# A change to a kernel

A Trainium2 kernel in raw Bass. Each change is traced through the code before it is run; then its result is given, and at the end why.

## The inputs

From the reference program:

~~~python
kernel_name = 'mk_flamingo_gated_d1_seqx_r4_717db2'
~~~

The reference program's inputs, by name, type and shape:

~~~text
x: float32 [4, 1024, 256]
ctx_1024: float32 [4, 64, 256]
g_xattn: float32 [1]
g_ffn: float32 [1]
L0_xattn_w_qs: float32 [16, 256, 64]
L0_xattn_w_ks: float32 [16, 256, 64]
L0_xattn_w_vs: float32 [16, 256, 64]
L0_xattn_w_proj: float32 [256, 1024]
L0_xattn_b_proj: float32 [256]
L0_ffn_gate_w: float32 [8, 256]
L0_ffn_w1: float32 [8, 256, 1024]
L0_ffn_w2: float32 [8, 1024, 256]
~~~

## The kernel

This version passes the check below. Parts that the changes do not touch are left out, as marked.

~~~python
from contextlib import ExitStack
import numpy as np
import concourse.bass as bass
from concourse import mybir
F32 = mybir.dt.float32
F16 = mybir.dt.float16
U32 = mybir.dt.uint32
I32 = mybir.dt.int32
ACT = mybir.ActivationFunctionType
ALU = mybir.AluOpType
AX = mybir.AxisListType
P = 128
B, L, D = 4, 1024, 256
M, H, DK = 64, 16, 64
E, F = 8, 1024
T = B * L
KD = D // P
NP = H // 2
TG = 4
G = TG * P
NG = T // G
GB = L // G
NS = NG * NP
FC = F // P
EPS = 1e-5
WS = 64.0
PS = 64.0
REGION = T + P
ROW = D + 2
NB = (2 * T + E * (P - 1)) // P
HELD = 1
BIG = 3.0e38
WN = 2 * KD * F
LAST = 5
WC = 8
def after(eng, sem, count):
    if isinstance(count, int) and count <= 0:
        return
    eng.wait_ge(sem, count)
def build(nc, x, ctxt, g_xattn, g_ffn, wq, wk, wv, wproj, bproj, gate, w1, w2, out):
    dram = dict(
        x=x, ctxt=ctxt, g_xattn=g_xattn, g_ffn=g_ffn, wq=wq, wk=wk, wv=wv, wproj=wproj, bproj=bproj, gate=gate, w1=w1, w2=w2,
        out=out,
        records=nc.dram_tensor("records", (E * REGION + P, ROW), F32, kind="Internal").ap(),
        w_split=nc.dram_tensor("w_split", (E, P, 2, WN), F16, kind="Internal").ap(),
    )
    with ExitStack() as keep:
        def sb(name, shape, dt):
            return keep.enter_context(nc.sbuf_tensor(name, shape, dt))
# ... lines 50 to 58 left out
def attention(nc, ctx, dram, ident, table, weights):
# ... lines 60 to 62 left out
    def sb(name, shape, dt):
        return ctx.enter_context(nc.sbuf_tensor(name, shape, dt))
    def psum(name, shape):
        return ctx.enter_context(nc.psum_tensor(name, shape, F32))
    def sem(name):
        return ctx.enter_context(nc.semaphore(name))
# ... lines 69 to 75 left out
    before = sb("before", [P, P], F16)
# ... lines 77 to 139 left out
    pj_ps = psum("pj_ps", [P, TG, D])
    job_ps = psum("job_ps", [P, G])
    gain_in, gate_in, bias_in, ctx_in, wk_in, wv_in, wq_in, wp_in = (sem(n) for n in (
        "gain_in", "gate_in", "bias_in", "ctx_in", "wk_in", "wv_in", "wq_in", "wp_in"))
# ... lines 144 to 146 left out
    xres_in = [sem(f"xres_in{i}") for i in range(2)]
    records_in = [sem(f"records_in{i}") for i in range(2)]
    pads_in, x1_stored = sem("pads_in"), sem("x1_stored")
    base_set, consts_set, k_zeroed, v_zeroed, wk_laid, setup_ops, tanh_done = (sem(n) for n in (
# ... lines 151 to 153 left out
    k_mm, k_hi, k_lo, v_mm, v_hi, v_lo = (sem(n) for n in ("k_mm", "k_hi", "k_lo", "v_mm", "v_hi", "v_lo"))
    ln1_ops, ln1_rstd, ln1_shift, xn_done, xt_tp, xt_hi, xt_lo = (sem(n) for n in ("ln1_ops", "ln1_rstd", "ln1_shift", "xn_done", "xt_tp", "xt_hi", "xt_lo"))
    q_mm, q_sb, q_hi, q_lo, s_mm, s_max, s_sub, e_x, pt_mm, e_hi, e_lo = (sem(n) for n in (
        "q_mm", "q_sb", "q_hi", "q_lo", "s_mm", "s_max", "s_sub", "e_x", "pt_mm", "e_hi", "e_lo"))
    e_sum, e_inv, p_nrm, ot_mm, r_mul, r_hi, r_lo, pj_mm = (sem(n) for n in (
        "e_sum", "e_inv", "p_nrm", "ot_mm", "r_mul", "r_hi", "r_lo", "pj_mm"))
    x1_done, ln2_ops, ln2_rstd, ln2_shift, ln2_done, rec_done, x2_tp, x2_copied = (sem(n) for n in (
        "x1_done", "ln2_ops", "ln2_rstd", "ln2_shift", "ln2_done", "rec_done", "x2_tp", "x2_copied"))
    lg_mm, lg_read, top_done, ed_done, m_done, pos_mm, pos_read, slots_done, route_ops = (sem(n) for n in (
        "lg_mm", "lg_read", "top_done", "ed_done", "m_done", "pos_mm", "pos_read", "slots_done", "route_ops"))
    split_hi, split_lo, pad_slots, table_ops = (sem(n) for n in ("split_hi", "split_lo", "pad_slots", "table_ops"))
    CONSTS = 12
    ROUTE = 17
    def pair_no(g, p):
        return g * NP + p
    def known(g, least):
        return not isinstance(g, int) or g >= least
    def has_next(g):
        return not isinstance(g, int) or g < NG - 1
    def at(ap, i, pattern, **sizes):
        return ap[i] if isinstance(i, int) else ap[bass.ds(i, 1)].rearrange(pattern, **sizes)
    def pieces(g, p):
        if isinstance(g, int) and g == 0:
            return range(2 * (p - 4), 2 * (p - 4) + 2) if p >= 4 else ()
        return (p,)
    def d_chunk(a, k):
        return a.rearrange("p (n k) -> p k n", k=KD)[:, k]
    def rows_by_head(w):
        return w.rearrange("h (p k) j -> p h (k j)", k=KD)
    def by_head(w_sb):
        return w_sb.rearrange("p (h n) -> p h n", h=H)
    def w_chunk(w_sb, k, first, n):
        return w_sb.rearrange("p (h k j) -> p k h j", h=H, k=KD)[:, k, first:first + n, :]
    def heads_of(wq, k, half):
        return wq[:, k, half * H * DK // 2:(half + 1) * H * DK // 2].rearrange("p (h j) -> p h j", j=DK)
    block = ctx.enter_context(nc.Block())
    @block.sync
    def _(sp):
# ... lines 192 to 195 left out
        def load_w1(e):
            after(sp, split_lo, WC * e - WC // 2)
            sp.dma_start(stage[:, 0:WN // 2].rearrange("p (k f) -> p k f", k=KD),
                         at(dram["w1"], e, "o d f -> (o d) f").rearrange("(k p) f -> p k f", p=P)).then_inc(stage_in[0], 16)
        def load_w2(e):
            after(sp, split_lo, WC * e)
            sp.dma_start(stage[:, WN // 2:WN].rearrange("p (c d) -> p c d", c=FC),
                         at(dram["w2"], e, "o f d -> (o f) d").rearrange("(c p) d -> p c d", p=P)).then_inc(stage_in[1], 16)
        def load_residual(g, par):
            if known(g, 2):
                sp.wait_ge(x1_stored, 16 * (g - 1))
                sp.wait_ge(rec_done, g - 1)
            sp.dma_start(xres[:, par], at(x_groups, g, "o p t d -> (o p) t d")).then_inc(xres_in[par], 16)
        def load_x(g, par):
            sp.wait_ge(xn_done, g - 1)
            sp.dma_start(xin[:, par], at(x_groups, g, "o p t d -> (o p) t d")).then_inc(x_in[par], 16)
        def store_x1(g, par):
            sp.wait_ge(x1_done, g + 1)
            sp.dma_start(at(out_groups, g, "o p t d -> (o p) t d"), xres[:, par]).then_inc(x1_stored, 16)
# ... lines 215 to 220 left out
        def group(g, par):
            load_residual(g, par)
            if not isinstance(g, int) or g + 2 < NG:
                load_x(g + 2, par)
            if known(g, 1):
                store_x1(g - 1, 1 - par)
            if known(g, HELD):
                store_split(g, 0)
            if has_next(g):
                load_w1(g + 1)
            if known(g, HELD):
                store_split(g, 1)
            if has_next(g):
                load_w2(g + 1)
        load_w1(0)
# ... lines 236 to 245 left out
        for e in range(E):
            first = sp.value_load(pad_first[0:1, e:e + 1], min_val=0, max_val=E * REGION)
            sp.dma_start(records[bass.ds(first, P), :], pad_rec[:, :]).then_inc(pads_in, 16)
        sp.wait_ge(pads_in, 16 * E)
        sp.wait_ge(x1_stored, 16 * NG)
# ... lines 251 to 253 left out
    def _(pe):
        pe.wait_ge(consts_set, 1)
        def x_transpose(g, k, bank):
            pe.wait_ge(xn_done, g + 1)
            for t in range(TG):
                last = nc.tensor.transpose(bank[:, t * P:(t + 1) * P], d_chunk(xn[:, t, :], k), ident[:, :])
            last.then_inc(xt_tp, 1)
        pe.wait_ge(ctx_in, 16)
        for k in range(KD):
# ... lines 263 to 282 left out
        def project_k(p):
# ... lines 284 to 290 left out
            for k in range(KD):
                last = nc.tensor.matmul(job_ps[:, 0:B * M], wk_cols[:, k, p * P:(p + 1) * P], ctx_t[:, k, :, 0, :],
                                        start=(k == 0), stop=(k == KD - 1))
            last.then_inc(k_mm, 1)
        def project_v(b):
            pe.wait_ge(wv_in, 16)
            for half in range(2):
                after(pe, v_lo, 2 * b + half - 1)
                for k in range(KD):
                    last = nc.tensor.matmul(pj_ps[:, 2 * half:2 * half + 2, :].rearrange("p a d -> p (a d)"),
                                            ctx_t[:, k, b, :, :].rearrange("p c m -> p (c m)"),
                                            w_chunk(wv_sb, k, half * H // 2, H // 2), start=(k == 0), stop=(k == KD - 1))
                last.then_inc(v_mm, 1)
# ... lines 304 to 315 left out
        def scores(b, n, p):
# ... lines 317 to 320 left out
            for t in range(TG):
                for i, (qt, kt) in enumerate(((q_h, kb_h), (q_h, kb_l), (q_l, kb_h))):
                    last = nc.tensor.matmul(s_ps[:, t].rearrange("p h m -> p (h m)"), qt[:, p % 2, t * P:(t + 1) * P],
                                            kt[:, b, p, :] if isinstance(b, int)
                                            else kt[:, bass.ds(b, 1), p, :].rearrange("p o m -> p (o m)"),
                                            start=(i == 0), stop=(i == 2))
            last.then_inc(s_mm, 1)
        def transpose_probs(n, p):
            pe.wait_ge(p_nrm, n + 1)
            after(pe, e_lo, n)
            for t in range(TG):
                last = nc.tensor.transpose(pt_ps[:, t * P:(t + 1) * P], pn[:, p % 2, t, :], ident[:, :])
            last.then_inc(pt_mm, 1)
        def probs_v(b, n, p):
            pe.wait_ge(e_lo, n + 1)
            if isinstance(n, int) and n == 0:
                pe.wait_ge(v_lo, 2)
                pe.wait_ge(wp_lo, 4)
            after(pe, r_mul, n)
            for i, (vt, et) in enumerate(((vb_h, e_h), (vb_h, e_l), (vb_l, e_h))):
                last = nc.tensor.matmul(ot_ps[:, :], vt[:, b, p].rearrange("p h w -> p (h w)") if isinstance(b, int)
                                        else vt[:, bass.ds(b, 1), p].rearrange("p o h w -> p (o h w)"),
                                        et[:, p % 2, :], start=(i == 0), stop=(i == 2))
            last.then_inc(ot_mm, 1)
        def project_out(g, n, p):
            pe.wait_ge(r_lo, n + 1)
            if isinstance(n, int) and n == 0:
                pe.wait_ge(v_lo, 2 * B)
                pe.wait_ge(bias_hi, 2)
                pe.wait_ge(consts_set, CONSTS)
            if p == 0:
                after(pe, x1_done, g)
            for t in range(TG):
                for i, (rt, wt) in enumerate(((r_h, wp_h), (r_h, wp_l), (r_l, wp_h))):
                    last = nc.tensor.matmul(pj_ps[:, t, :], rt[:, p % 2, t * P:(t + 1) * P], wt[:, p, :],
                                            start=(p == 0 and i == 0 and t % 2 == 0), stop=False, skip_group_check=True)
                if p == NP - 1:
                    for i in range(2):
                        last = nc.tensor.matmul(pj_ps[:, t, :], ones[0:1, :], bias_rows[0:1, i, :],
                                                start=False, stop=(i == 1), skip_group_check=True)
            last.then_inc(pj_mm, 1)
        def x2_transpose(g, par, k):
            pe.wait_ge(ln2_done, g + 1)
            for t in range(TG):
                last = nc.tensor.transpose(job_ps[:, t * P:(t + 1) * P], rec[:, par, 0, t, k * P:(k + 1) * P], ident[:, :])
            last.then_inc(x2_tp, 1)
        def logits(g):
            pe.wait_ge(x2_copied, 2 * g + 2)
            for t in range(TG):
                for k in range(KD):
                    last = nc.tensor.matmul(job_ps[:, t * E:(t + 1) * E], x2t[:, k, t * P:(t + 1) * P], gate_t[:, k, :],
                                            start=(k == 0), stop=(k == KD - 1))
            last.then_inc(lg_mm, 1)
        def positions(g, count=False):
            pe.wait_ge(m_done, g + 1)
            for t in range(TG):
                o = job_ps[:, t * E:(t + 1) * E]
                nc.tensor.matmul(o, ones[:, :], seen_h[:, :], start=True, stop=False)
                for v in range(t):
                    nc.tensor.matmul(o, ones[:, :], mboth[:, v, :], start=False, stop=False)
                last = nc.tensor.matmul(o, before[:, :], mboth[:, t, :], start=False, stop=True)
            if count:
                o = job_ps[:, TG * E:(TG + 1) * E]
                nc.tensor.matmul(o, ones[:, :], seen_h[:, :], start=True, stop=False)
                for v in range(TG):
                    last = nc.tensor.matmul(o, ones[:, :], mboth[:, v, :], start=False, stop=(v == TG - 1))
            last.then_inc(pos_mm, 1)
        def small_job(g, k, p):
            if p == 0 and known(g, 2):
                x2_transpose(g - 2, k, 0)
            if p == 1 and known(g, 2):
                pe.wait_ge(x2_copied, 2 * g - 3)
                x2_transpose(g - 2, k, 1)
            if p == 2 and known(g, 2):
                logits(g - 2)
            if p == 3 and known(g, 2):
                positions(g - 2)
            if p == 4 and has_next(g):
                if known(g, 2):
                    pe.wait_ge(pos_read, g - 1)
                elif g == 0:
                    pe.wait_ge(k_lo, p + 1)
                x_transpose(g + 1, 0, job_ps)
            if p == 5 and has_next(g):
                pe.wait_ge(xt_lo, 2 * g + 3)
                if isinstance(g, int) and g == 0:
                    pe.wait_ge(k_lo, p + 1)
                x_transpose(g + 1, 1, job_ps)
        def step(b, g, k, p, pairs_back=LAST):
            n = pair_no(g, p)
            def back(lag):
                if p >= lag:
                    return b, g, p - lag
                return (b if k else b - 1), g - 1, p - lag + NP
            project_q(g, p, k)
            if isinstance(g, int) and g == 0:
                project_k(p)
            if pairs_back >= 1:
                scores(back(1)[0], n - 1, back(1)[2])
            if pairs_back >= 3:
                transpose_probs(n - 3, back(3)[2])
            if isinstance(g, int) and g == 0 and p < 4:
                transpose_wp(p)
            if isinstance(g, int) and g == 0 and 1 <= p <= B:
                project_v(p - 1)
            if pairs_back >= 4:
                probs_v(back(4)[0], n - 4, back(4)[2])
            small_job(g, k, p)
            if pairs_back >= 5:
                project_out(back(5)[1], n - 5, back(5)[2])
        for k in range(GB):
            for p in range(NP):
                step(0, k, k, p, pairs_back=min(LAST, k * NP + p))
        with pe.Fori(1, B - 1) as b:
            for k in range(GB):
                for p in range(NP):
                    step(b, b * GB + k, k, p)
        for k in range(GB):
            for p in range(NP):
                step(B - 1, NG - GB + k, k, p)
        for p in range(LAST):
            n = NS + p
            if p < 1:
                scores(B - 1, n - 1, NP + p - 1)
            if p < 3:
                transpose_probs(n - 3, NP + p - 3)
            if p < 4:
                probs_v(B - 1, n - 4, NP + p - 4)
            if p == 0:
                pe.wait_ge(pos_read, NG - 2)
                x2_transpose(NG - 2, 0, 0)
            if p == 1:
                pe.wait_ge(x2_copied, 2 * NG - 3)
                x2_transpose(NG - 2, 0, 1)
            if p == 2:
                logits(NG - 2)
            if p == 3:
                positions(NG - 2)
            project_out(NG - 1, n - 5, NP + p - 5)
        pe.wait_ge(pos_read, NG - 1)
        for k in range(KD):
            after(pe, x2_copied, 2 * NG - 2 + k)
            x2_transpose(NG - 1, 1, k)
        logits(NG - 1)
        positions(NG - 1, count=True)
    @block.scalar
    def _(act):
        act.dma_start(by_head(wq_sb), rows_by_head(dram["wq"])).then_inc(wq_in, 16)
        act.dma_start(gate_sb[:, :], dram["gate"]).then_inc(gate_in, 16)
        act.dma_start(tanhs[:, 0:1], dram["g_xattn"].partition_broadcast(P)).then_inc(gain_in, 16)
        act.dma_start(tanhs[:, 1:2], dram["g_ffn"].partition_broadcast(P)).then_inc(gain_in, 16)
        act.dma_start(bias_sb[:, :], dram["bproj"].rearrange("(o d) -> o d", o=1)).then_inc(bias_in, 16)
        act.dma_start(wp_sb, dram["wproj"].rearrange("(c p) n -> p c n", p=P)).then_inc(wp_in, 16)
        act.dma_start(by_head(wv_sb), rows_by_head(dram["wv"])).then_inc(wv_in, 16)
        def ln1_apply(g, par):
            act.wait_ge(ln1_shift, g + 1)
            after(act, xt_tp, 2 * g)
            for t in range(TG):
                last = nc.scalar.activation(xn[:, t, :], xin[:, par, t, :], ACT.Identity, bias=shift[:, 0, t:t + 1], scale=rstd[:, 0, t:t + 1])
            last.then_inc(xn_done, 1)
        def split_x(g, par, k, bank):
            act.wait_ge(xt_tp, 2 * g + k + 1)
            if known(g, 2):
                act.wait_ge(q_mm, pair_no(g - 2, NP))
            nc.scalar.copy(xt_h[:, par, k, :], bank[:, :]).then_inc(xt_hi, 1)
        def split_wq(half):
            for k in range(KD):
                last = nc.scalar.mul(heads_of(wq_h, k, half), w_chunk(wq_sb, k, half * H // 2, H // 2), WS)
            last.then_inc(wq_hi, 1)
        act.wait_ge(ctx_tp, 1)
        for c in range(2):
            nc.scalar.copy(ctx_t[:, :, :, c, :], s_ps[:].rearrange("p t h m -> p (t h m)").rearrange(
                "p (k b m) -> p k b m", k=KD, b=B)).then_inc(ctx_copied, 1)
        ln1_apply(0, 0)
        act.wait_ge(wq_in, 16)
        split_wq(0)
        for k in range(KD):
            split_x(0, 0, k, q_ps[k])
        split_wq(1)
        act.wait_ge(gate_tp, 1)
        nc.scalar.copy(gate_t[:, :, :], ot_ps[:, 0:KD * E].rearrange("p (k e) -> p k e", k=KD)).then_inc(gate_copied, 1)
        act.wait_ge(bias_in, 16)
        nc.scalar.mul(bias_rows[:, 0, :], bias_sb[:, :], WS).then_inc(bias_hi, 1)
        def split_k(p):
            act.wait_ge(k_mm, p + 1)
            if p == 0:
                act.wait_ge(k_zeroed, 2)
            for h in range(2):
                r = slice(h * M, (h + 1) * M)
                last = nc.scalar.copy(kb_h[r, :, p, r], job_ps[r, 0:B * M].rearrange("p (b m) -> p b m", b=B))
            last.then_inc(k_hi, 1)
        def split_v(b):
            if b == 0:
                act.wait_ge(v_zeroed, 2)
            for half in range(2):
                act.wait_ge(v_mm, 2 * b + half + 1)
                for h in range(2):
                    r = slice(h * M, (h + 1) * M)
                    last = nc.scalar.copy(vb_h[r, b, half * TG:half * TG + TG, h, :],
                                          pj_ps[r, 2 * half:2 * half + 2, :].rearrange("p a (q h j) -> p (a q) h j", q=2, h=2)[:, :, h, :])
                last.then_inc(v_hi, 1)
        def split_wp(part):
            act.wait_ge(wp_tp, part + 1)
            nc.scalar.mul(wp_h[:, 2 * part:2 * part + 2, :], ot_ps[:, :].rearrange("p (q d) -> p q d", q=2), WS).then_inc(wp_hi, 1)
        def copy_q(n, p):
            act.wait_ge(q_mm, n + 1)
            if isinstance(n, int) and n == 0:
                act.wait_ge(wq_lo, 2)
            if isinstance(n, int) and n == 4:
                act.wait_ge(wp_lo, 4)
            after(act, r_mul, n - NP + 1)
            nc.scalar.mul(q32[:, p, :], q_ps[p % 2][:, :], 1.0 / WS).then_inc(q_sb, 1)
            after(act, s_mm, n - 1)
            nc.scalar.mul(q_h[:, p % 2, :], q_ps[p % 2][:, :], 1.0 / WS).then_inc(q_hi, 1)
        def probs_hi(n, p):
            act.wait_ge(pt_mm, n + 1)
            after(act, ot_mm, n - 1)
            nc.scalar.mul(e_h[:, p % 2, :], pt_ps[:, :], PS).then_inc(e_hi, 1)
        def exps(n, p):
            act.wait_ge(s_sub, n + 1)
            after(act, p_nrm, n - 1)
            nc.scalar.activation(ex[:, p % 2].rearrange("p t m -> p (t m)"),
                                 ssub[:, p % 2].rearrange("p t h m -> p (t h m)"), ACT.Exp).then_inc(e_x, 1)
        def product_hi(n, p):
            act.wait_ge(r_mul, n + 1)
            after(act, pj_mm, n - 1)
            nc.scalar.copy(r_h[:, p % 2, :], r32[:, p % 2, :]).then_inc(r_hi, 1)
        def x2_copy(g, k):
            act.wait_ge(x2_tp, 2 * g + k + 1)
            if k == 0:
                after(act, lg_mm, g)
            nc.scalar.copy(x2t[:, k, :], job_ps[:, :]).then_inc(x2_copied, 1)
        def exp_delta(g):
            act.wait_ge(top_done, g + 1)
            nc.scalar.activation(edelta[:, :], delta[:, :], ACT.Exp).then_inc(ed_done, 1)
        def ln2_apply(g, par, scattered):
            act.wait_ge(ln2_shift, g + 1)
            after(act, records_in[par], scattered)
            for t in range(TG):
                last = nc.scalar.activation(rec[:, par, 0, t, 0:D], xres[:, par, t, :], ACT.Identity,
                                            bias=shift[:, 1, t:t + 1], scale=rstd[:, 1, t:t + 1])
            last.then_inc(ln2_done, 1)
        def second_record(g, par):
            act.wait_ge(ln2_done, g + 1)
            nc.scalar.copy(rec[:, par, 1, :, 0:D], rec[:, par, 0, :, 0:D]).then_inc(rec_done, 1)
        def expert_hi(e, i):
            half = 2 * i // WC
            act.wait_ge(stage_in[half], 16 * e + 16)
            if known(e, HELD + 1):
                act.wait_ge(split_stored[half], 16 * (e - HELD))
            c = slice(i * WN // WC, (i + 1) * WN // WC)
            dst = weights[:, e] if isinstance(e, int) and e < HELD else split
            nc.scalar.mul(dst[:, 0, c], stage[:, c], WS).then_inc(split_hi, 1)
        def step(b, g, k, p, pairs_back=LAST):
            n = pair_no(g, p)
            first = isinstance(g, int) and g == 0
            copy_q(n, p)
            if first:
                split_k(p)
            if pairs_back >= 3:
                probs_hi(n - 3, (p - 3) % NP)
            if first and p < 4:
                split_wp(p)
            if first and 1 <= p <= B:
                split_v(p - 1)
            if p == 7 and known(g, 1):
                ln2_apply(g - 1, 1 - k, (16 + 32 * TG * (b if k else b - 1)) if known(g, 3) else 0)
            if pairs_back >= 1:
                exps(n - 1, (p - 1) % NP)
            if pairs_back >= 4:
                product_hi(n - 4, (p - 4) % NP)
            if p in (0, 1) and known(g, 2):
                x2_copy(g - 2, p)
            if p == 1 and known(g, 2):
                second_record(g - 2, k)
            if p == 3 and has_next(g):
                ln1_apply(g + 1, 1 - k)
            if p in (4, 5) and has_next(g):
                split_x(g + 1, 1 - k, p - 4, job_ps)
            if p == 3 and known(g, 2):
                exp_delta(g - 2)
            for i in pieces(g, p):
                expert_hi(g, i)
        for k in range(GB):
            for p in range(NP):
                step(0, k, k, p, pairs_back=min(LAST, k * NP + p))
            if k == 0:
                act.wait_ge(gain_in, 32)
                nc.scalar.activation(tanhs[:, :], tanhs[:, :], ACT.Tanh).then_inc(tanh_done, 1)
        with act.Fori(1, B - 1) as b:
            for k in range(GB):
                for p in range(NP):
                    step(b, b * GB + k, k, p)
        for k in range(GB):
            for p in range(NP):
                step(B - 1, NG - GB + k, k, p)
        for p in range(LAST):
            n = NS + p
            if p < 3:
                probs_hi(n - 3, NP + p - 3)
            if p < 1:
                exps(n - 1, NP + p - 1)
            if p < 4:
                product_hi(n - 4, NP + p - 4)
            if p in (0, 1):
                x2_copy(NG - 2, p)
            if p == 1:
                second_record(NG - 2, 0)
            if p == 3:
                exp_delta(NG - 2)
        ln2_apply(NG - 1, 1, 16 + 32 * TG * (B - 1))
        for k in range(KD):
            x2_copy(NG - 1, k)
        second_record(NG - 1, 1)
        exp_delta(NG - 1)
    @block.vector
    def _(dve):
        for i, t in enumerate((kb_h, kb_l)):
            nc.vector.memset(t[:].rearrange("p b n m -> p (b n m)").bitcast(U32), 0).then_inc(k_zeroed, 1)
        nc.vector.memset(seen[:, :], 0.0)
        nc.vector.memset(seen_h[:, :], 0.0)
        def ln1(g, par):
            dve.wait_ge(x_in[par], 16 * (g // 2) + 16 if isinstance(g, int) else g)
            for t in range(TG):
                last = nc.vector.bn_stats(stats[:, 0, t, :], xin[:, par, t, :])
            last.then_inc(ln1_ops, 1)
        def ln1_moments(g):
            dve.wait_ge(ln1_ops, 3 * g + 1)
            after(dve, xn_done, g)
            nc.vector.memset(vare[:, 0, :], EPS)
            for t in range(TG):
                last = nc.vector.bn_aggr(mv[:, 0, t, :], stats[:, 0, t, :])
            last.then_inc(ln1_ops, 1)
            dve.wait_ge(ln1_ops, 3 * g + 2)
            nc.vector.tensor_tensor(vare[:, 0, :], vare[:, 0, :], mv[:, 0, :, 1], ALU.add).then_inc(ln1_ops, 1)
        def ln1_shift_of(g):
            dve.wait_ge(ln1_rstd, g + 1)
            nc.vector.scalar_tensor_tensor(shift[:, 0, :], mv[:, 0, :, 0], -1.0, rstd[:, 0, :], ALU.mult, ALU.mult).then_inc(ln1_shift, 1)
        def split_x(g, par, k, bank):
            dve.wait_ge(xt_hi, 2 * g + k + 1)
            nc.vector.tensor_tensor(xt_l[:, par, k, :], bank[:, :], xt_h[:, par, k, :], ALU.subtract).then_inc(xt_lo, 1)
# ... lines 662 to 671 left out
        for k in range(KD):
            split_x(0, 0, k, q_ps[k])
        split_wq(1)
        dve.wait_ge(wk_in, 16)
# ... lines 676 to 679 left out
        nc.vector.scalar_tensor_tensor(bias_rows[:, 1, :], bias_sb[:, :], WS, bias_rows[:, 0, :],
                                       ALU.mult, ALU.subtract).then_inc(bias_hi, 1)
        def split_k(p):
            dve.wait_ge(k_hi, p + 1)
            for h in range(2):
                r = slice(h * M, (h + 1) * M)
                last = nc.vector.tensor_tensor(kb_l[r, :, p, r], job_ps[r, 0:B * M].rearrange("p (b m) -> p b m", b=B),
                                               kb_h[r, :, p, r], ALU.subtract)
            last.then_inc(k_lo, 1)
        def split_v(b):
            for half in range(2):
                dve.wait_ge(v_hi, 2 * b + half + 1)
                for h in range(2):
                    r = slice(h * M, (h + 1) * M)
                    c = slice(half * TG, half * TG + TG)
                    last = nc.vector.tensor_tensor(vb_l[r, b, c, h, :],
                                                   pj_ps[r, 2 * half:2 * half + 2, :].rearrange("p a (q h j) -> p (a q) h j", q=2, h=2)[:, :, h, :],
                                                   vb_h[r, b, c, h, :], ALU.subtract)
                last.then_inc(v_lo, 1)
        def split_wp(part):
            dve.wait_ge(wp_hi, part + 1)
            nc.vector.scalar_tensor_tensor(wp_l[:, 2 * part:2 * part + 2, :], ot_ps[:, :].rearrange("p (q d) -> p q d", q=2), WS,
                                           wp_h[:, 2 * part:2 * part + 2, :], ALU.mult, ALU.subtract).then_inc(wp_lo, 1)
        def score_max(n, p):
            dve.wait_ge(s_mm, n + 1)
            nc.vector.tensor_reduce(smax[:, p % 2], s_ps[:, :, :, :], AX.X, ALU.max).then_inc(s_max, 1)
        def score_sub(n, p):
            dve.wait_ge(s_max, n + 1)
            after(dve, e_x, n - 1)
            nc.vector.tensor_tensor(ssub[:, p % 2], s_ps[:, :, :, :],
                                    smax[:, p % 2].unsqueeze(3).broadcast_to([P, TG, 2, M]), ALU.subtract).then_inc(s_sub, 1)
        def exp_sum(n, p):
            dve.wait_ge(e_x, n + 1)
            nc.vector.tensor_reduce(esum[:, p % 2], ex[:, p % 2].rearrange("p t (h m) -> p t h m", h=2), AX.X, ALU.add).then_inc(e_sum, 1)
            dve.wait_ge(e_sum, n + 1)
            after(dve, p_nrm, n - 1)
            nc.vector.reciprocal(rinv[:, p % 2], esum[:, p % 2]).then_inc(e_inv, 1)
        def probs_lo(n, p):
            dve.wait_ge(e_hi, n + 1)
            nc.vector.scalar_tensor_tensor(e_l[:, p % 2, :], pt_ps[:, :], PS, e_h[:, p % 2, :], ALU.mult, ALU.subtract).then_inc(e_lo, 1)
        def times_q(n, p):
            dve.wait_ge(ot_mm, n + 1)
            dve.wait_ge(q_sb, n + 1)
            after(dve, r_lo, n - 1)
            nc.vector.scalar_tensor_tensor(r32[:, p % 2, :], ot_ps[:, :], 1.0 / PS, q32[:, p, :], ALU.mult, ALU.mult).then_inc(r_mul, 1)
        def residual(g, par):
            dve.wait_ge(pj_mm, pair_no(g, NP))
            dve.wait_ge(xres_in[par], 16 * (g // 2) + 16 if isinstance(g, int) else g)
            nc.vector.scalar_tensor_tensor(xres[:, par], pj_ps[:, :, :], gains[:, 0:1], xres[:, par],
                                           ALU.mult, ALU.add).then_inc(x1_done, 1)
        def ln2(g, par):
            dve.wait_ge(x1_done, g + 1)
            for t in range(TG):
                last = nc.vector.bn_stats(stats[:, 1, t, :], xres[:, par, t, :])
            last.then_inc(ln2_ops, 1)
            dve.wait_ge(ln2_ops, 3 * g + 1)
            nc.vector.memset(vare[:, 1, :], EPS)
            for t in range(TG):
                last = nc.vector.bn_aggr(mv[:, 1, t, :], stats[:, 1, t, :])
            last.then_inc(ln2_ops, 1)
            dve.wait_ge(ln2_ops, 3 * g + 2)
            nc.vector.tensor_tensor(vare[:, 1, :], vare[:, 1, :], mv[:, 1, :, 1], ALU.add).then_inc(ln2_ops, 1)
        def ln2_shift_of(g):
            dve.wait_ge(ln2_rstd, g + 1)
            nc.vector.scalar_tensor_tensor(shift[:, 1, :], mv[:, 1, :, 0], -1.0, rstd[:, 1, :], ALU.mult, ALU.mult).then_inc(ln2_shift, 1)
        def expert_lo(e, i):
            dve.wait_ge(split_hi, WC * e + i + 1)
            c = slice(i * WN // WC, (i + 1) * WN // WC)
            dst = weights[:, e] if isinstance(e, int) and e < HELD else split
            nc.vector.scalar_tensor_tensor(dst[:, 1, c], stage[:, c], WS, dst[:, 0, c], ALU.mult, ALU.subtract).then_inc(split_lo, 1)
        def over_e(a):
            return a.unsqueeze(2).broadcast_to([P, TG, E])
        def choose(g):
            done = g * ROUTE
            def link(ins, i):
                ins.then_inc(route_ops, 1)
                dve.wait_ge(route_ops, done + i)
            dve.wait_ge(lg_mm, g + 1)
            nc.vector.tensor_copy(lg[:, :, :], job_ps[:, 0:TG * E].rearrange("p (t e) -> p t e", t=TG)).then_inc(lg_read, 1)
            dve.wait_ge(lg_read, g + 1)
            for c, src in enumerate((lg, lg2)):
                i = 6 * c
                link(nc.vector.tensor_reduce(top[:, c, :], src[:, :, :], AX.X, ALU.max), i + 1)
                link(nc.vector.tensor_tensor(cand[:, :, :], src[:, :, :], over_e(top[:, c, :]), ALU.is_lt), i + 2)
                link(nc.vector.scalar_tensor_tensor(cand[:, :, :], cand[:, :, :], float(E), iota_e[:, :, :], ALU.mult, ALU.add), i + 3)
                link(nc.vector.tensor_reduce(choice[:, c, :], cand[:, :, :], AX.X, ALU.min), i + 4)
                link(nc.vector.tensor_tensor(mask[:, c], iota_e[:, :, :], over_e(choice[:, c, :]), ALU.is_equal), i + 5)
                if c == 0:
                    link(nc.vector.scalar_tensor_tensor(lg2[:, :, :], mask[:, 0], -BIG, lg[:, :, :], ALU.mult, ALU.add), i + 6)
            nc.vector.tensor_tensor(delta[:, :], top[:, 1, :], top[:, 0, :], ALU.subtract).then_inc(top_done, 1)
            nc.vector.tensor_tensor(mboth[:, :, :], mask[:, 0], mask[:, 1], ALU.add).then_inc(m_done, 1)
        def place(g, par):
            done = g * ROUTE
            dve.wait_ge(pos_mm, g + 1)
            nc.vector.tensor_tensor(pos[:, :, :], job_ps[:, 0:TG * E].rearrange("p (t e) -> p t e", t=TG), e_off[:, :, :],
                                    ALU.add).then_inc(pos_read, 1)
            dve.wait_ge(ed_done, g + 1)
            nc.vector.tensor_scalar(wsum[:, :], edelta[:, :], 1.0, None, ALU.add).then_inc(route_ops, 1)
            nc.vector.tensor_reduce(mtiles[:, :], mboth[:, :, :].rearrange("p t e -> p e t"), AX.X, ALU.add).then_inc(route_ops, 1)
            dve.wait_ge(pos_read, g + 1)
            for c in range(2):
                nc.vector.tensor_tensor(mask[:, c], pos[:, :, :], mask[:, c], ALU.mult).then_inc(route_ops, 1)
            dve.wait_ge(route_ops, done + 13)
            nc.vector.reciprocal(wfirst[:, :], wsum[:, :]).then_inc(route_ops, 1)
            nc.vector.tensor_tensor(seen[:, :], seen[:, :], mtiles[:, :], ALU.add).then_inc(route_ops, 1)
            dve.wait_ge(route_ops, done + 15)
            with nc.allow_low_precision(reason="one term of each sum is not zero: a row number, exact in float32"):
                for c in range(2):
                    nc.vector.tensor_reduce(slot[:, par, c, :], mask[:, c], AX.X, ALU.add)
            dve.wait_ge(route_ops, done + 17)
            nc.vector.tensor_copy(seen_h[:, :], seen[:, :])
            nc.vector.tensor_scalar(rec[:, par, 0, :, D + 1], wfirst[:, :], gains[:, 1:2], None, ALU.mult)
            nc.vector.scalar_tensor_tensor(rec[:, par, 1, :, D + 1], wfirst[:, :], gains[:, 1:2], edelta[:, :], ALU.mult, ALU.mult)
            for c in range(2):
                nc.vector.tensor_copy(rec[:, par, c, :, D].bitcast(U32), tok_ids[:, :])
            nc.vector.tensor_scalar(tok_ids[:, :], tok_ids[:, :], float(G), None, ALU.add).then_inc(slots_done, 1)
        def step(b, g, k, p, pairs_back=LAST):
            n = pair_no(g, p)
            first = isinstance(g, int) and g == 0
            if first:
                split_k(p)
            if pairs_back >= 2:
                exp_sum(n - 2, (p - 2) % NP)
            if p == 3 and has_next(g):
                ln1_shift_of(g + 1)
            if p == 0 and has_next(g):
                ln1_of(b, g, k)
            if p == 1 and has_next(g):
                ln1_moments(g + 1)
            if p == 6 and known(g, 1):
                ln2(g - 1, 1 - k)
            if p == 5 and known(g, 1):
                residual_of(b, g, k)
            if pairs_back >= 1:
                score_max(n - 1, (p - 1) % NP)
                score_sub(n - 1, (p - 1) % NP)
            if pairs_back >= 3:
                probs_lo(n - 3, (p - 3) % NP)
            if first and p < 4:
                split_wp(p)
            if first and 1 <= p <= B:
                split_v(p - 1)
            if pairs_back >= 4:
                times_q(n - 4, (p - 4) % NP)
            for i in pieces(g, p):
                expert_lo(g, i)
            if p in (4, 5) and has_next(g):
                split_x(g + 1, 1 - k, p - 4, job_ps)
            if p == 2 and known(g, 2):
                choose(g - 2)
            if p == 3 and known(g, 2):
                place(g - 2, k)
            if p == 6 and known(g, 1):
                ln2_shift_of(g - 1)
        def ln1_of(b, g, k):
            if isinstance(b, int):
                ln1(g + 1, 1 - k)
                return
            par = 1 - k
            dve.wait_ge(x_in[par], (b + k) * 16 + 16)
            for t in range(TG):
                last = nc.vector.bn_stats(stats[:, 0, t, :], xin[:, par, t, :])
            last.then_inc(ln1_ops, 1)
        def residual_of(b, g, k):
            if isinstance(b, int):
                residual(g - 1, 1 - k)
                return
            par = 1 - k
            dve.wait_ge(pj_mm, pair_no(g - 1, NP))
            dve.wait_ge(xres_in[par], (b + k) * 16)
            nc.vector.scalar_tensor_tensor(xres[:, par], pj_ps[:, :, :], gains[:, 0:1], xres[:, par],
                                           ALU.mult, ALU.add).then_inc(x1_done, 1)
        for k in range(GB):
            for p in range(NP):
                step(0, k, k, p, pairs_back=min(LAST, k * NP + p))
            if k == 0:
                dve.wait_ge(tanh_done, 1)
                nc.vector.tensor_scalar(gains[:, :], tanhs[:, :], 1.0 / WS, None, ALU.mult).then_inc(setup_ops, 1)
                dve.wait_ge(setup_ops, 1)
        with dve.Fori(1, B - 1) as b:
            for k in range(GB):
                for p in range(NP):
                    step(b, b * GB + k, k, p)
        for k in range(GB):
            for p in range(NP):
                step(B - 1, NG - GB + k, k, p)
        for p in range(LAST):
            n = NS + p
            if p < 2:
                exp_sum(n - 2, NP + p - 2)
            if p < 1:
                score_max(n - 1, NP + p - 1)
                score_sub(n - 1, NP + p - 1)
            if p < 3:
                probs_lo(n - 3, NP + p - 3)
            if p < 4:
                times_q(n - 4, NP + p - 4)
            if p == 2:
                choose(NG - 2)
            if p == 3:
                place(NG - 2, 0)
        residual(NG - 1, 1)
        ln2(NG - 1, 1)
        ln2_shift_of(NG - 1)
        choose(NG - 1)
        dve.wait_ge(pos_mm, NG)
        counts = job_ps[0:1, TG * E:(TG + 1) * E]
        nc.vector.tensor_copy(count1[:, :], counts).then_inc(table_ops, 1)
        nc.vector.tensor_tensor(pad_first[:, :], counts, e_off[0:1, 0, :], ALU.add).then_inc(pad_slots, 1)
        place(NG - 1, 1)
        dve.wait_ge(table_ops, 1)
        def link(ins, i):
            ins.then_inc(table_ops, 1)
            dve.wait_ge(table_ops, i)
        link(nc.vector.tensor_tensor(under[:, :, :], steps_128[:, :, :], count1[:, :].unsqueeze(2).broadcast_to([1, E, T // P]), ALU.is_lt), 2)
        link(nc.vector.tensor_reduce(blocks[:, :], under[:, :, :], AX.X, ALU.add), 3)
        link(nc.vector.tensor_tensor(cum[:, :, :], upto[:, :, :], blocks[:, :].unsqueeze(1).broadcast_to([1, E, E]), ALU.mult), 4)
        link(nc.vector.tensor_reduce(ends[:, :], cum[:, :, :], AX.X, ALU.add), 5)
        link(nc.vector.tensor_tensor(past[:, :, :], block_no[:, :, :], ends[:, :].unsqueeze(1).broadcast_to([1, NB, E]), ALU.is_ge), 6)
        link(nc.vector.tensor_reduce(blk_e[:, :], past[:, :, :], AX.X, ALU.add), 7)
        link(nc.vector.tensor_tensor(past[:, :, :], past[:, :, :], blocks[:, :].unsqueeze(1).broadcast_to([1, NB, E]), ALU.mult), 8)
        link(nc.vector.tensor_reduce(blk_s[:, :], past[:, :, :], AX.X, ALU.add), 9)
        link(nc.vector.tensor_tensor(blk_s[:, :], block_no[:, :, 0], blk_s[:, :], ALU.subtract), 10)
        link(nc.vector.tensor_scalar(blk_s[:, :], blk_s[:, :], float(P), None, ALU.mult), 11)
        link(nc.vector.scalar_tensor_tensor(blk_s[:, :], blk_e[:, :], float(REGION), blk_s[:, :], ALU.mult, ALU.add), 12)
        nc.vector.tensor_scalar(table[:, NB:2 * NB], blk_s[:, :], float(E * REGION), None, ALU.min).then_inc(table_ops, 1)
        nc.vector.tensor_scalar(table[:, 0:NB], blk_e[:, :], float(E - 1), None, ALU.min).then_inc(table_ops, 1)
        dve.wait_ge(table_ops, 14)
    @block.gpsimd
    def _(pool):
        nc.gpsimd.memset(ident[:, :], 0.0).then_inc(base_set, 1)
        nc.gpsimd.memset(ones[:, :], 1.0).then_inc(base_set, 1)
        nc.gpsimd.memset(before[:, :], 1.0).then_inc(base_set, 1)
        nc.gpsimd.memset(upto[:, :, :], 1.0).then_inc(base_set, 1)
# ... lines 914 to 922 left out
        def ln_rstd(i, g, ops, done):
            pool.wait_ge(ops, 3 * g + 3)
            nc.gpsimd.tensor_tensor(rstd[:, i, :], vare[:, i, :], minus_half[:, :], ALU.pow).then_inc(done, 1)
        def count_up(dst, pattern, channel):
            nc.gpsimd.iota(dst, pattern=pattern, base=0, channel_multiplier=channel,
                           allow_small_or_imprecise_dtypes=True).then_inc(consts_set, 1)
# ... lines 929 to 940 left out
        def split_q(n, p):
            pool.wait_ge(q_hi, n + 1)
            nc.gpsimd.tensor_tensor(q_l[:, p % 2, :], q32[:, p, :], q_h[:, p % 2, :], ALU.subtract).then_inc(q_lo, 1)
        def normalize(n, p):
            pool.wait_ge(e_inv, n + 1)
            after(pool, pt_mm, n - 1)
            nc.gpsimd.tensor_tensor(pn[:, p % 2].rearrange("p t (h m) -> p t h m", h=2), ex[:, p % 2].rearrange("p t (h m) -> p t h m", h=2),
                                    rinv[:, p % 2].unsqueeze(3).broadcast_to([P, TG, 2, M]), ALU.mult).then_inc(p_nrm, 1)
        def product_lo(n, p):
            pool.wait_ge(r_hi, n + 1)
            nc.gpsimd.tensor_tensor(r_l[:, p % 2, :], r32[:, p % 2, :], r_h[:, p % 2, :], ALU.subtract).then_inc(r_lo, 1)
        def scatter(g, par, i):
# ... lines 953 to 957 left out
            pool.indirect_dma_start(records, bass.IndirectOffsetOnAxis(slot[:, par, c, t:t + 1], 0),
                                    rec[:, par, c, t, :], None).then_inc(records_in[par], 16)
        def step(g, k, p, pairs_back=LAST):
            n = pair_no(g, p)
            if pairs_back >= 2:
                normalize(n - 2, (p - 2) % NP)
            split_q(n, p)
            if p == 2 and has_next(g):
                ln_rstd(0, g + 1, ln1_ops, ln1_rstd)
            if p == 6 and known(g, 1):
                ln_rstd(1, g - 1, ln2_ops, ln2_rstd)
            if pairs_back >= 4:
                product_lo(n - 4, (p - 4) % NP)
            if p >= 4 and known(g, 2):
                scatter(g - 2, k, p - 4)
            if p < 4 and known(g, 3):
                scatter(g - 3, 1 - k, p + 4)
        for g in range(GB + 1):
            for p in range(NP):
                step(g, g % 2, p, pairs_back=min(LAST, g * NP + p))
                if g == 0 and p == 2:
                    pool.wait_ge(consts_set, CONSTS)
                    pool.indirect_dma_start(dram["out"], bass.IndirectOffsetOnAxis(pad_rec[:, D:D + 1].bitcast(U32), 0), pad_rec[:, 0:D],
                                            None).then_inc(records_in[0], 16)
                    pool.indirect_dma_start(records, bass.IndirectOffsetOnAxis(spare_slot[:, :], 0), pad_rec[:, :],
                                            None).then_inc(records_in[1], 16)
        with pool.Fori(1, B - 1) as b:
            for k in range(GB):
# ... lines 986 to 999 left out
        for par in range(2):
            pool.wait_ge(records_in[par], 16 + 32 * TG * B)
def experts(nc, ctx, dram, ident, table, loads_base, weights):
    records, out = dram["records"], dram["out"]
    def sb(name, shape, dt):
        return ctx.enter_context(nc.sbuf_tensor(name, shape, dt))
    def psum(name, shape):
        return ctx.enter_context(nc.psum_tensor(name, shape, F32))
    def sem(name):
        return ctx.enter_context(nc.semaphore(name))
    RB = 4
# ... lines 1011 to 1027 left out
    HEAD = RB
    TRIPS = (NB - HEAD - RB) // RB
    TAIL = HEAD + TRIPS * RB
# ... lines 1031 to 1038 left out
    def there(i):
        return not isinstance(i, int) or i < NB
    def before_now(i):
        return not isinstance(i, int) or i >= 0
    def expert_of(eng, i):
        return eng.value_load(table[0:1, i:i + 1] if isinstance(i, int) else table[0:1, bass.ds(i, 1)], min_val=0, max_val=E - 1)
    def weights_at(e, s, start, n):
        return weights[:, bass.ds(e, 1), s, start:start + n]
    def block_loads(i, r):
        if isinstance(i, int):
            return 16 * (i // RB + 1)
        return (i - r) * (16 // RB) + 16
    block = ctx.enter_context(nc.Block())
    @block.sync
    def _(sp):
        sp.wait_ge(loads, 1)
        for e in range(HELD, E):
            sp.dma_start(weights[:, e], dram["w_split"][e]).then_inc(loads, 16)
            sp.wait_ge(loads, 1 + 16 * (e - HELD + 1))
# ... lines 1058 to 1084 left out
        def step(i, r):
            if there(i + 1):
                transpose_x(i + 1, (r + 1) % RB)
            hidden(i, r)
            if before_now(i - 1):
                down(i - 1, (r - 1) % RB, expert_of(pe, i - 1))
# ... lines 1091 to 1094 left out
    def _(act):
        def load_rows(i, r):
            first = act.value_load(table[0:1, NB + i:NB + i + 1] if isinstance(i, int) else table[0:1, bass.ds(i + NB, 1)],
                                   min_val=0, max_val=E * REGION)
            after(act, x_lo, i - RB + 1)
            after(act, meta_done, i - RB + 1)
            act.dma_start(rows[:, r, :], records[bass.ds(first, P), :]).then_inc(rows_in[r], 16)
        def x_high(i, r):
            act.wait_ge(xt_mm, i + 1)
            after(act, h_mm, i - 1)
            nc.scalar.copy(xt_h[:, r % 2], xt_ps[:, 0:KD, :]).then_inc(x_hi, 1)
        def silu(i, r):
            act.wait_ge(h_mm, i + 1)
            after(act, h_lo, i - 1)
            nc.scalar.activation(hid[:, r % 2], h_ps[r % 2][:, :, :], ACT.Silu, scale=1.0 / WS).then_inc(h_act, 1)
# ... lines 1110 to 1114 left out
        def step(i, r):
            if there(i + 1):
                x_high(i + 1, (r + 1) % RB)
            if there(i + RB):
                load_rows(i + RB, r)
            silu(i, r)
            if before_now(i - 1):
                weigh(i - 1, (r - 1) % RB)
# ... lines 1123 to 1146 left out
        def step(i, r):
            if there(i + 1):
                x_low(i + 1, (r + 1) % RB)
                take_w1(i + 1, (r + 1) % RB)
            split_h(i, r)
# ... lines 1152 to 1157 left out
        def step(i, r):
            pool.wait_ge(y_out, i + 1)
            after(pool, added, i * 16)
            pool.wait_ge(mark_set, i + 1)
            nc.gpsimd.tensor_tensor(wait_mark[:, 1:2], wait_mark[:, 0:1], wait_mark[:, 0:1], ALU.add).then_inc(mark_set, 1)
            pool.indirect_dma_start(out, bass.IndirectOffsetOnAxis(meta[:, r, 0:1].bitcast(U32), 0), y[:, r % 2, :], None,
                                    compute_op=ALU.add).then_inc(added, 16)
# ... lines 1165 to 1167 left out
def kernel(x, ctx_1024, g_xattn, g_ffn, L0_xattn_w_qs, L0_xattn_w_ks, L0_xattn_w_vs, L0_xattn_w_proj, L0_xattn_b_proj,
# ... lines 1169 to 1175 left out
    inputs = {n: nc.dram_tensor(f"in_{n}", given[n].shape, F32, kind="ExternalInput").ap() for n in given}
    out = nc.dram_tensor("out", (T + P, D), F32, kind="ExternalOutput").ap()
# ... lines 1178 to 1181 left out
~~~

## The check

Each version is built for the chip and then run in the instruction-level simulator with its race detector on. The run must end, and the outputs must be finite and agree with the reference within bounds. A version can fail by a data race, a semaphore race, a deadlock, NaN or inf, wrong values, a read of memory that it has not written, or a refusal by the build. The simulator fills memory that was never written with NaN and refuses most reads of bytes that still belong to an earlier tile. The race detector takes semaphore waits and drains, with what follows from them, as order. Queue order serves between TensorE's matmuls and transposes, except in the row-tile case below; on another engine it does not order a compute instruction's write after an earlier compute instruction's read, whatever the distance. It also counts as data races, when nothing orders them, two engines on one PSUM bank and 32-partition quadrant, reads included; two matmuls from different row tiles of one tiling mode into one bank and quadrant; and two Pool instructions in which different Q7 cores both read or both write the same 16 partitions, the cores being counted from each operand's start partition. A wait on an engine's compute instruction covers its earlier compute instructions. Most reads of SBUF or PSUM bytes last written under another tensor's name are refused, padding included.

## Change 1, to the kernel above

~~~diff
--- before.py
+++ after.py
@@ -425,9 +425,9 @@
                 project_v(p - 1)
             if pairs_back >= 4:
                 probs_v(back(4)[0], n - 4, back(4)[2])
-            small_job(g, k, p)
             if pairs_back >= 5:
                 project_out(back(5)[1], n - 5, back(5)[2])
+            small_job(g, k, p)
         for k in range(GB):
             for p in range(NP):
                 step(0, k, k, p, pairs_back=min(LAST, k * NP + p))
@@ -446,6 +446,7 @@
                 transpose_probs(n - 3, NP + p - 3)
             if p < 4:
                 probs_v(B - 1, n - 4, NP + p - 4)
+            project_out(NG - 1, n - 5, NP + p - 5)
             if p == 0:
                 pe.wait_ge(pos_read, NG - 2)
                 x2_transpose(NG - 2, 0, 0)
@@ -456,7 +457,6 @@
                 logits(NG - 2)
             if p == 3:
                 positions(NG - 2)
-            project_out(NG - 1, n - 5, NP + p - 5)
         pe.wait_ge(pos_read, NG - 1)
         for k in range(KD):
             after(pe, x2_copied, 2 * NG - 2 + k)
@@ -472,12 +472,14 @@
         act.dma_start(bias_sb[:, :], dram["bproj"].rearrange("(o d) -> o d", o=1)).then_inc(bias_in, 16)
         act.dma_start(wp_sb, dram["wproj"].rearrange("(c p) n -> p c n", p=P)).then_inc(wp_in, 16)
         act.dma_start(by_head(wv_sb), rows_by_head(dram["wv"])).then_inc(wv_in, 16)
-        def ln1_apply(g, par):
-            act.wait_ge(ln1_shift, g + 1)
-            after(act, xt_tp, 2 * g)
-            for t in range(TG):
+        def ln1_apply(g, par, tiles=range(TG)):
+            if tiles[0] == 0:
+                act.wait_ge(ln1_shift, g + 1)
+                after(act, xt_tp, 2 * g)
+            for t in tiles:
                 last = nc.scalar.activation(xn[:, t, :], xin[:, par, t, :], ACT.Identity, bias=shift[:, 0, t:t + 1], scale=rstd[:, 0, t:t + 1])
-            last.then_inc(xn_done, 1)
+            if tiles[-1] == TG - 1:
+                last.then_inc(xn_done, 1)
         def split_x(g, par, k, bank):
             act.wait_ge(xt_tp, 2 * g + k + 1)
             if known(g, 2):
@@ -553,13 +555,15 @@
         def exp_delta(g):
             act.wait_ge(top_done, g + 1)
             nc.scalar.activation(edelta[:, :], delta[:, :], ACT.Exp).then_inc(ed_done, 1)
-        def ln2_apply(g, par, scattered):
-            act.wait_ge(ln2_shift, g + 1)
-            after(act, records_in[par], scattered)
-            for t in range(TG):
+        def ln2_apply(g, par, scattered, tiles=range(TG)):
+            if tiles[0] == 0:
+                act.wait_ge(ln2_shift, g + 1)
+                after(act, records_in[par], scattered)
+            for t in tiles:
                 last = nc.scalar.activation(rec[:, par, 0, t, 0:D], xres[:, par, t, :], ACT.Identity,
                                             bias=shift[:, 1, t:t + 1], scale=rstd[:, 1, t:t + 1])
-            last.then_inc(ln2_done, 1)
+            if tiles[-1] == TG - 1:
+                last.then_inc(ln2_done, 1)
         def second_record(g, par):
             act.wait_ge(ln2_done, g + 1)
             nc.scalar.copy(rec[:, par, 1, :, 0:D], rec[:, par, 0, :, 0:D]).then_inc(rec_done, 1)
@@ -574,6 +578,10 @@
         def step(b, g, k, p, pairs_back=LAST):
             n = pair_no(g, p)
             first = isinstance(g, int) and g == 0
+            if p in (1, 2) and known(g, 2):
+                x2_copy(g - 2, p - 1)
+            if p in (5, 6) and has_next(g):
+                split_x(g + 1, 1 - k, p - 5, job_ps)
             copy_q(n, p)
             if first:
                 split_k(p)
@@ -584,19 +592,19 @@
             if first and 1 <= p <= B:
                 split_v(p - 1)
             if p == 7 and known(g, 1):
-                ln2_apply(g - 1, 1 - k, (16 + 32 * TG * (b if k else b - 1)) if known(g, 3) else 0)
+                ln2_apply(g - 1, 1 - k, (16 + 32 * TG * (b if k else b - 1)) if known(g, 3) else 0, range(TG // 2))
+            if p == 0 and known(g, 2):
+                ln2_apply(g - 2, k, 0, range(TG // 2, TG))
+            if p == 3 and has_next(g):
+                ln1_apply(g + 1, 1 - k, range(TG // 2))
+            if p == 4 and has_next(g):
+                ln1_apply(g + 1, 1 - k, range(TG // 2, TG))
             if pairs_back >= 1:
                 exps(n - 1, (p - 1) % NP)
             if pairs_back >= 4:
                 product_hi(n - 4, (p - 4) % NP)
-            if p in (0, 1) and known(g, 2):
-                x2_copy(g - 2, p)
             if p == 1 and known(g, 2):
                 second_record(g - 2, k)
-            if p == 3 and has_next(g):
-                ln1_apply(g + 1, 1 - k)
-            if p in (4, 5) and has_next(g):
-                split_x(g + 1, 1 - k, p - 4, job_ps)
             if p == 3 and known(g, 2):
                 exp_delta(g - 2)
             for i in pieces(g, p):
@@ -622,8 +630,10 @@
                 exps(n - 1, NP + p - 1)
             if p < 4:
                 product_hi(n - 4, NP + p - 4)
-            if p in (0, 1):
-                x2_copy(NG - 2, p)
+            if p == 0:
+                ln2_apply(NG - 2, 0, 0, range(TG // 2, TG))
+            if p in (1, 2):
+                x2_copy(NG - 2, p - 1)
             if p == 1:
                 second_record(NG - 2, 0)
             if p == 3:
@@ -808,6 +818,12 @@
                 ln1_moments(g + 1)
             if p == 6 and known(g, 1):
                 ln2(g - 1, 1 - k)
+            if p in (5, 6) and has_next(g):
+                split_x(g + 1, 1 - k, p - 5, job_ps)
+            if p == 3 and known(g, 2):
+                choose(g - 2)
+            if p == 4 and known(g, 2):
+                place(g - 2, k)
             if p == 5 and known(g, 1):
                 residual_of(b, g, k)
             if pairs_back >= 1:
@@ -823,12 +839,6 @@
                 times_q(n - 4, (p - 4) % NP)
             for i in pieces(g, p):
                 expert_lo(g, i)
-            if p in (4, 5) and has_next(g):
-                split_x(g + 1, 1 - k, p - 4, job_ps)
-            if p == 2 and known(g, 2):
-                choose(g - 2)
-            if p == 3 and known(g, 2):
-                place(g - 2, k)
             if p == 6 and known(g, 1):
                 ln2_shift_of(g - 1)
         def ln1_of(b, g, k):
@@ -874,9 +884,9 @@
                 probs_lo(n - 3, NP + p - 3)
             if p < 4:
                 times_q(n - 4, NP + p - 4)
-            if p == 2:
+            if p == 3:
                 choose(NG - 2)
-            if p == 3:
+            if p == 4:
                 place(NG - 2, 0)
         residual(NG - 1, 1)
         ln2(NG - 1, 1)
~~~

### Trace

1. Hunks in order.
- PE `step`: `small_job` (job_ps, last of the step) now follows `project_out` (pj_ps).
- PE tail: `project_out` is issued before the tail small jobs.
- ACT `ln1_apply` and `ln2_apply`: a `tiles` argument. The waits go with tile 0, the increments (xn_done, ln2_done) with tile 3.
- ACT `step`: `x2_copy(g-2, p-1)` at p 1, 2 and `split_x(g+1, .., p-5)` at p 5, 6, both at the start of the step. ln2 halves run at p 7 and the next group's p 0; ln1 halves run at p 3 and 4.
- ACT tail: second ln2 half at p 0, x2 copies at p 1, 2.
- DVE `step`: `split_x` at p 5, 6 (was 4, 5), `choose` at p 3 (was 2), `place` at p 4 (was 3), all ahead of `residual_of`.
- DVE tail: `choose` at p 3, `place` at p 4.

2. PE hunk. Does moving `project_out` ahead of the small job close a cycle in a steady group? `project_out(n-5)` waits `r_lo >= n-4`. That is Pool `product_lo(n-5)`, issued in Pool's previous step after `r_hi`, which comes from ACT's previous step. Neither needs this step's small job. Its p 0 wait concerns the group whose eight pairs were finished five steps earlier. No cycle appears here.

3. ln2 halves, middle group g=5. ACT p 7 of group 5 does tiles 0, 1 of group 4 after `ln2_shift >= 5`. ACT p 0 of group 6 does tiles 2, 3 and increments ln2_done to 5. PE p 0 of group 6 has `x2_transpose(4)` waiting `ln2_done >= 5`. ACT reaches the second half after `copy_q` and `probs_hi`, which need PE's `project_q` and `transpose_probs` of that step, both issued before the small job. The waits of the first half precede the second in ACT's queue. xres[par] is reloaded only after `rec_done`, which `second_record` gives after ln2_done. shift[:,1] and rstd[:,1] are rewritten around p 6. With g=2, p 0 handles group 0, whose first half ran at g=1, p 7. Tail: first half of NG-2 at g=NG-1, p 7; second at tail p 0. The halves pair up.

4. ln1 halves. ACT p 3 waits `ln1_shift >= g+2`; p 4 finishes, xn_done becomes g+2. PE p 4 `x_transpose(g+1, 0, job_ps)` waits `xn_done >= g+2`, after everything ACT p 4 needs from PE p 4. The next `ln1_moments` waits xn_done. This closes.

5. choose/place, middle group. PE p 2 ends with logits, waiting `x2_copied >= 2g-2`; ACT gives that at the start of p 2, from x2_tp of PE p 1. DVE p 3 `choose` waits `lg_mm >= g-1`. PE p 3 `positions` waits m_done from that. DVE p 4 `place` waits `pos_mm >= g-1` and `ed_done >= g-1`, the latter from ACT p 3. PE p 4 waits `pos_read >= g-1`, given early in DVE p 4. Every edge points backward or earlier within the step.

6. split_x in a middle group. PE p 4 ends with the k=0 transpose. ACT p 5 starts with split_x, giving xt_hi = 2g+3. DVE p 5 subtracts, giving xt_lo = 2g+3, before its `score_max`. PE p 5 small job waits `xt_lo >= 2g+3`, at the end of its step. No `project_k` is present, since that runs only for g == 0, so this is sound.

7. Group 0, where job_ps has another user. Does `project_k` still fit between the x transposes? PE at g=0:
- p 4: `project_k(4)` writes job_ps[:, 0:256]. The small job waits `k_lo >= 5`, then `x_transpose(1, 0, job_ps)` writes all 512 columns and xt_tp becomes 3.
- p 5: `project_q`, then `project_k(5)` writes job_ps[:, 0:256] again with start=True. Only later does the small job of p 5 wait `xt_lo >= 2*0+3`.

The transposed x in job_ps is consumed by ACT split_x(1, k=0) (xt_hi 3) and DVE split_x (xt_lo 3).

8. What can hold `project_k(5)` back? Its first lines are left out. The DVE read by split_x(1, 0) must be ordered before this overwrite. In the passing version that read was near the end of DVE step 4, after `split_k(4)`, so `k_lo >= 5` does not cover it. A later DVE event that could cover it belongs to step 5, whose first instruction is `split_k(5)` and itself needs `project_k(5)`. The printed order therefore leaves xt_lo reaching 3, or something equivalent to it, as the order that the passing version must have. The diff does not alter `project_k`.

9. DVE step 5 at g=0 after the change. First comes:
`if first: split_k(p)`
which does `dve.wait_ge(k_hi, p + 1)`, i.e. k_hi >= 6. Only afterwards comes
`if p in (5, 6) and has_next(g): split_x(g + 1, 1 - k, p - 5, job_ps)`.
The old placement `p in (4, 5)` put it in step 4, ahead of `split_k(5)`.

10. ACT step 5 at g=0: `split_x(1, 1, 0, job_ps)` passes on xt_tp 3 and sets xt_hi 3. Then `copy_q(5)`, then `split_k(5)` with `act.wait_ge(k_mm, p + 1)`, k_mm >= 6. k_mm reaches 6 only by `project_k(5)`.

11. Joined up: PE before `project_k(5)` needs xt_lo = 3; xt_lo = 3 needs DVE past `split_k(5)`; that needs k_hi = 6; that needs ACT `split_k(5)`, k_mm = 6; that needs `project_k(5)`. This is a closed cycle, on every schedule. ACT's early move of split_x does not help, because the DVE half comes behind `split_k`.

12. If the unseen guard did not exist, `project_k(5)` would overwrite x columns before DVE subtracts, and nothing would order it after ACT's `split_x` read of job_ps, a PSUM bank race. That guard cannot be absent, because the same overwrite stood against the step 4 DVE read in the version that passes. p 6 repeats the pattern: `project_k(6)` against split_x(1, 1), behind `split_k(6)`.

13. Tail. `choose(NG-2)` at p 3 and `place` at p 4 lie within `range(LAST)` = 0..4. ACT x2_copy at tail p 2 serves PE logits at tail p 2, and PE positions follow at p 3. `residual(NG-1, 1)` comes after place. No further fault here.

14. Weighing: the steady loops and the tail hold. Group 0, step 5 has the cycle of step 11, met early in the run and certain once the hidden guard is what the passing order demands. A race is the fallback. The forecast is a hang.

Verdict before the run: it deadlocks (chance of passing: 4 in 100).

### Result

The version deadlocked.

~~~text
DeadlockException: Deadlock detected!
simulate(): machine quiescent with 18 timeline(s) still parked — deadlock:
  Core 0: PE waits for DVE, DVE waits for ACT, ACT waits for PE.
  The program has branches, so an instruction said to be still to come may never run.
  Core 0: PE is stuck at I-570 (Matmult, kernel.py:292): xt_lo (Sem149) is 2 and must be >= 3. DVE I-4496 (TensorTensor, kernel.py:671) would add 1, but comes 5 instructions after I-4488, where DVE is stuck; 9 more instructions would add to it.
  Core 0: DVE is stuck at I-4488 (TensorTensor, kernel.py:696): k_hi (Sem138) is 5 and must be >= 6. ACT I-3325 (TensorCopy, kernel.py:512) would add 1, but comes 1 instruction after I-3324, where ACT is stuck; 2 more instructions would add to
~~~

## Trying a fix

Step 11 found this cycle: PE in `project_k` (xt_lo 2, needs 3), DVE in `split_k(5)` (k_hi 5, needs 6), ACT short of its copy. The repair must supply xt_lo before `split_k`; step 12's p 6 repeat is mended by the same move.

~~~diff
--- before.py
+++ after.py
@@ -807,4 +807,6 @@
             n = pair_no(g, p)
             first = isinstance(g, int) and g == 0
+            if p in (5, 6) and has_next(g):
+                split_x(g + 1, 1 - k, p - 5, job_ps)
             if first:
                 split_k(p)
@@ -819,6 +821,4 @@
             if p == 6 and known(g, 1):
                 ln2(g - 1, 1 - k)
-            if p in (5, 6) and has_next(g):
-                split_x(g + 1, 1 - k, p - 5, job_ps)
             if p == 3 and known(g, 2):
                 choose(g - 2)
~~~

DVE step 5 now needs only xt_hi 3, which ACT gives at the start of its step 5 from the transpose of PE step 4; xt_lo 3 then frees `project_k(5)`. Step 6 does the same with xt_lo 4. Later groups also subtract before `exp_sum`, but wait only on PE's previous step. Counts stay the same. The remaining risk is a wait in a left-out line or a fault that the early hang hid. Chance of passing: 88 in 100.

The patched version passed the check.

The run confirms the cure in simulation; the patched version was not run on a chip. "needs only xt_hi 3" is true of step 5's first wait alone: `split_k` still needs k_hi 6. Later groups do not "wait only on PE's previous step" either, since `split_x` waits on ACT. Given up are `exp_sum` ahead of `split_x` at p 5 and 6, and `ln2` ahead of it at p 6. In DVE's program order the patch puts `split_x` back where the original kernel had it, since the end of step 4 is the start of step 5, and the end of step 5 that of step 6; the rest of the change stays. Confining the move to group 0 would also meet the cycle, but that was not run.

## Why change 1 failed

The rule comes from the code: each engine takes its waits in program order, so an increment queued behind a wait cannot come before that wait passes; where the wait itself depends on the increment, neither ever happens. In the original kernel `split_x` for k=0 closed DVE step 4, ahead of `split_k(5)`.

A chip would hang too: these are the program's own semaphore waits, and the Trainium skill, under "Debugging Trainium Hangs", lists unsatisfiable waits as a cause of hangs.

The trace in hindsight. The forecast of a hang was right. Steps 8 to 11 decided it. One side remark is false, without bearing on the verdict: step 2 says that the p 0 wait of `project_out` concerns pairs finished five steps earlier. That wait, `after(pe, x1_done, g)`, is reached at PE's p 5; the previous group's last `project_out` was issued at p 4, one step earlier, and `x1_done` comes from DVE's `residual_of` at p 5. It closes no cycle in a steady group, since what DVE's p 5 needs up to `residual_of` is nothing that PE issues after that wait.

Steps 8, 11 and 12 rested on the left-out head of `project_k`: the guard was inferred from the overwrite of `job_ps` and the passing order. The result settles it for `project_k(5)`, since PE is stuck at a Matmult for want of `xt_lo`. The second occurrence named in step 12, `project_k(6)` against `split_x(1, 1)`, was not reached in the failing version; the patched version does not have it, as its `split_x` at p 6 also precedes `split_k(6)`.

To carry over. When an instruction whose increment frees a shared buffer is moved behind other waits on its own engine, check for each of those waits whether it depends, also through other engines, on an instruction that the increment must release. Do this in every group, and in a special first group separately, since it may have users of the buffer that the steady groups lack.
